# A change to a kernel

A Trainium2 kernel in raw Bass for eight cores. Each change is traced through the code before it is run; then its result is given, and at the end why.

## The inputs

The reference program's inputs, by name, type and shape, before any split over the cores:

~~~text
L0_attn_x: float32 [4, 2048, 2048]
L0_attn_w_qkv: float32 [2048, 6144]
L0_attn_w_g: float32 [2048, 2048]
L0_attn_w_proj: float32 [2048, 2048]
L0_attn_gn_weight: float32 [2048]
L0_attn_gn_bias: float32 [2048]
L0_ffn_simple_bias: float32 [2048]
L0_ffn_w_down: float32 [32, 2048]
L0_ffn_w_up: float32 [2048, 32]
L0_ffn_w_router: float32 [3, 2048]
L0_ffn_ln1_scale: float32 [2048]
L0_ffn_ln1_bias: float32 [2048]
L0_ffn_wq: float32 [2048, 2048]
L0_ffn_wk: float32 [2048, 2048]
L0_ffn_wv: float32 [2048, 2048]
L0_ffn_wo: float32 [2048, 2048]
L0_ffn_ln2_scale: float32 [2048]
L0_ffn_ln2_bias: float32 [2048]
L0_ffn_w_ff1: float32 [8192, 2048]
L0_ffn_w_ff2: float32 [2048, 8192]
~~~

## The kernel

This version passes the check below. Parts that the changes do not touch are left out, as marked.

~~~python
import numpy as np
import ml_dtypes
from contextlib import ExitStack
import concourse.bass as bass
import concourse.mybir as mybir
from concourse import bacc
from concourse.bass_utils import run_bass_kernel_spmd
F32 = mybir.dt.float32
BF16 = mybir.dt.bfloat16
I32 = mybir.dt.int32
U32 = mybir.dt.uint32
AF = mybir.ActivationFunctionType
ALU = mybir.AluOpType
AX = mybir.AxisListType
P = 128
BFDT = ml_dtypes.bfloat16
C = 2048
CT = 16
H = 16
EPS = 1e-5
SKIP = 1.0e6
LOG_EXP = "natural_log_exp_and_others"
U_RV, U_RKT, U_PJ, U_FV = 0, 16, 32, 48
U_RK, U_RQ, U_G, U_FQ, U_FK, U_WO = 64, 80, 96, 112, 128, 144
U_F1, U_F2, U_WD, U_N = 160, 224, 288, 289
# ... lines 26 to 30 left out
B_SEL = B_A0 + 17
def chunks(total, w=512):
    return [(o, min(w, total - o)) for o in range(0, total, w)]
class Role:
    def __init__(self, left, own, parts):
        self.L, self.OT = left, own
# ... lines 37 to 44 left out
        self.NR = len(parts)
# ... lines 46 to 49 left out
    def plan(self):
        self.plan_s0()
        self.plan_pieces()
        self.plan_ffn()
        self.plan_units()
    def plan_s0(self):
        L, TT = self.L, self.TT
        it = []
        def v(p, t):
            it.append(("V", p, t))
            if 1 <= t <= L:
                it.append(("S", p, t - 1))
# ... lines 62 to 95 left out
        def put(at, *x):
            extra.setdefault(min(at, len(gates) - 1), []).extend(x)
# ... lines 98 to 129 left out
    def plan_ffn(self):
# ... lines 131 to 162 left out
        for h in range(H):
            big = [x for x in ph[h + 1] if x[0] in ("FK", "FV")]
            T = 4 * len(big)
# ... lines 166 to 172 left out
    def plan_units(self):
        L, TT = self.L, self.TT
        un, self.umap = [], {}
        slot_of = {}
        def add(key, src, slot, rel):
            self.umap[key] = len(un)
            un.append((src, slot, rel))
# ... lines 180 to 198 left out
        for ct in range(CT):
# ... lines 200 to 214 left out
        def fv(g):
            for q in range(4):
                add(("FV", g, q), U_FV + g * 4 + q, vs[q], ("fp", self.fidx[("FV", g, TT - 1)]))
        def fk(h):
            add(("FK", h), U_FK + h, kk[h % 4], ("fp", self.fidx[("FK", h, len(self.all_ch) - 1)]))
# ... lines 220 to 229 left out
        for ct in range(CT):
            add(("WO", ct), U_WO + ct, s[k % 8], ("wo", (ct, self.NR - 1)))
            k += 1
        for q in range(4):
            for i in range(16):
                add(("F1", q * 16 + i), U_F1 + q * 16 + i, s[k % 8], ("f1", (q * 16 + i, self.NR - 1)))
                k += 1
            for ct in range(CT):
                add(("F2", q, ct), U_F2 + q * 16 + ct, s[k % 8], ("f2", (q, ct, self.NR - 1)))
                k += 1
        self.units = un
        def after(m):
            u = max(self.umap[x[:2]] for x in self.pieces[:m + 1] if x[0] in ("K", "Q", "G"))
            return u + 8
        ex = {}
        ex.setdefault(after(self.pidx[("R1",)]), []).append(("wup",))
        for st in range(self.OT):
            m = self.pidx[("R2", self.range_of[st])]
            if st >= 2:
                m = max(m, self.pidx[("TS", st - 2, 1)])
            ex.setdefault(after(m), []).append(("slot", st))
        self.rows = [(k, st) for st in range(self.OT) for k in ("x0", "s", "x1")]
        u = self.umap[("FK", 2)]
        for i, x in enumerate(self.rows):
            ex.setdefault(u + i // 2, []).append(("row",) + x)
        self.extra = ex
        GS = 4 * self.NR
        self.back = {}
        for g in range(3):
            for j in range(1, GS):
                a, e = (j - 1) * self.OT // (GS - 1), j * self.OT // (GS - 1)
                i = (g + 1) * GS + j
                self.back[(i // self.NR, i % self.NR)] = [(g, st) for st in range(a, e)]
        f1 = [(f, r) for r in range(self.NR) for f in range(4)]
        f1 += [(f, r) for f in range(4, 16) for r in range(self.NR)]
        self.ff = [("F1", f, r) for f, r in f1]
        for q in range(4):
            if q:
                self.ff += [("F1", f, r) for f in range(q * 16, q * 16 + 16) for r in range(self.NR)]
            for ct in range(CT):
                self.ff += [("F2", q, ct, r) for r in range(self.NR)]
        self.ffidx = {x: n for n, x in enumerate(self.ff)}
ROLES = [Role(0, 10, [4, 3, 3]), Role(10, 6, [3, 3])]
class Count:
    def __init__(self):
        self.full, self.known = False, {}
        self.now = {}
    def up(self, sem, key, n=1):
        self.now[sem] = self.now.get(sem, 0) + n
        self.known[sem, key] = self.now[sem]
        return n
    def at(self, sem, key):
        return self.known[sem, key] if self.full else 1
class Sems:
    def __init__(self, nc, es):
        self.nc, self.es, self.have = nc, es, {}
    def __getitem__(self, name):
        if name not in self.have:
            self.have[name] = self.es.enter_context(self.nc.semaphore("s_" + name))
        return self.have[name]
class Mem:
    def __init__(self, nc, tag):
        self.nc, self.tag, self.top = nc, tag, 16512
        self.peak = 0
    def new(self, name, shape, dtype):
        n = 1
        for s in shape[1:]:
            n *= s
        b = n * (2 if dtype == BF16 else 4)
        b = (b + 31) // 32 * 32
        t = self.nc.alloc_sbuf_tensor_at(self.tag + name, list(shape), dtype, offset=self.top)
        self.top += b
        self.peak = max(self.peak, self.top)
        assert self.top <= 229344, (name, self.top)
        return t
class Bufs:
    def __init__(self, nc, r, tag, ps):
        m = Mem(nc, tag)
        L, OT, TT, OWN, TK = r.L, r.OT, r.TT, r.OWN, r.TK
# ... lines 309 to 337 left out
        self.ring = [m.new(f"ring{i}", [P, C], BF16) for i in range(8)]
# ... lines 339 to 418 left out
        W = max(w for _, _, _, w in r.ranges)
# ... lines 420 to 431 left out
        if L:
            assert m.top <= z2
            m.top = z3d
            self.vg = [m.new(f"vg{i}", [P, TT, 512], BF16) for i in range(2)]
# ... lines 436 to 441 left out
            self.sts = m.new("sts", [P, C], BF16)
        m.top = x0
        self.x2 = m.new("x2", [P, CT, OWN], F32)
        assert m.top <= z2
        m.top = z2
        self.x2n = m.new("x2n", [P, CT, OWN], BF16)
        m.top = z3
        self.h = m.new("h", [P, 16, OWN], BF16)
        m.top = z3 + 4 * OWN * 2
        self.xr = [m.new(f"xr{i}", [P, OWN], BF16) for i in range(3)]
        self.xc = [m.new(f"xc{i}", [P, W], BF16) for i in range(3)]
        self.xq = [m.new(f"xq{i}", [P, W], BF16) for i in range(3)]
        ztb = m.top
        self.ta = [m.new(f"ta{i}", [P, 2, W], F32) for i in range(2)]
        self.ms = m.new("ms", [P, OWN], F32)
        self.rv = m.new("rv", [P, OWN], F32)
        m.top = z3 + 4 * OWN * 2
        self.tb = [m.new(f"tb{i}", [P, 2, W], BF16) for i in range(2)]
        assert m.top <= ztb
        m.top = z2
        self.sgb = m.new("sgb", [P, 4, OWN], BF16)
        self.xo = [m.new("xo0", [P, OT, 512], F32)]
        self.sv = m.new("sv", [P, OT, 512], BF16)
        assert m.top <= z3
        m.top = x0
        self.xo += [m.new(f"xo{g}", [P, OT, 512], F32) for g in range(1, 4)]
        self.peak = m.peak
class Body:
    def __init__(self, r, b, d, s, c):
        self.r, self.b, self.d, self.s, self.c = r, b, d, s, c
    def slot(self, key):
        return self.r.units[self.r.umap[key]][1]
    def wsem(self, key):
        return "w%d" % self.slot(key)
    def fvec(self, k, ct):
        return self.b.cf[:, F_VEC + k * CT + ct:F_VEC + k * CT + ct + 1]
    def fcol(self, k):
        return self.b.cf[:, k:k + 1]
    def bf(self, bank):
        return self.b.ps[bank][:].bitcast(BF16)
    def freed(self, m):
        kind = self.r.pieces[m][0]
        if kind in ("K", "Q"):
            return "pfd", m
        if kind in ("G", "MK", "RR", "PB", "PR"):
            return "pfa", m
        if kind == "TS":
            return ("tsa" if self.r.pieces[m][2] == 0 else "tsd"), m
        return "pfx", m
    def pe_s0(self, pe):
# ... lines 492 to 495 left out
        for x in r.s0:
            kind, t = x[0], x[-1]
            if kind == "T":
                pe.wait_ge(s["xn"], c.at("xn", t))
                if t:
                    pe.wait_ge(s["ta"], c.at("ta", t - 1))
                for k in range(8):
                    i = pe.transpose(self.bf(6)[:, k * P:(k + 1) * P],
                                     b.xt[t % r.NX][:, k * P:(k + 1) * P], eye)
                i.then_inc(s["tp"], c.up("tp", (t, 0)))
                if t:
                    pe.wait_ge(s["td"], c.at("td", t - 1))
                for k in range(8):
                    i = pe.transpose(self.bf(7)[:, k * P:(k + 1) * P],
                                     b.xt[t % r.NX][:, (k + 8) * P:(k + 9) * P], eye)
                i.then_inc(s["tp"], c.up("tp", (t, 1)))
                continue
            p = x[1]
# ... lines 514 to 527 left out
            if t == 0:
                for q in range(4):
                    w = (name, p, q)
                    pe.wait_ge(s[self.wsem(w)], c.at(self.wsem(w), w))
            pe.wait_ge(s["ta"], c.at("ta", t))
            pe.wait_ge(s["td"], c.at("td", t))
            if n >= 4:
# ... lines 535 to 541 left out
    def act_s0(self, act):
# ... lines 543 to 545 left out
        for t in range(r.TT):
# ... lines 547 to 552 left out
            if t:
                act.wait_ge(s["tp"], c.at("tp", (t - 1, 0)))
                act.activation(b.xn[:, 0:8, (t - 1) * P:t * P],
                               self.bf(6).rearrange("p (a n) -> p a n", n=P),
                               AF.Copy).then_inc(s["ta"], c.up("ta", t - 1))
            act.wait_ge(s["nm"], c.at("nm", t))
            act.wait_ge(s["rs"], c.at("rs", t))
            if t >= r.NX:
                act.wait_ge(s["tp"], c.at("tp", (t - r.NX, 1)))
                if t - r.NX >= r.L:
                    row = "row%d" % (t % r.NX)
# ... lines 564 to 566 left out
        t = r.TT
        act.wait_ge(s["tp"], c.at("tp", (t - 1, 0)))
        act.activation(b.xn[:, 0:8, (t - 1) * P:t * P],
                       self.bf(6).rearrange("p (a n) -> p a n", n=P),
                       AF.Copy).then_inc(s["ta"], c.up("ta", t - 1))
        act.wait_ge(s["rp0"], c.at("rp0", 2))
        act.activation(b.rp[:], b.lv[:], AF.Ln, bias=self.fcol(F_EPS1),
# ... lines 574 to 620 left out
    def dve_router(self, dve, k):
        r, b, s, c = self.r, self.b, self.s, self.c
        o, j = divmod(k, 2)
        x = (r.TT + o) % 3
        dve.wait_ge(s["x%d" % x], c.at("x%d" % x, ("r", o)))
        dve.wait_ge(s["dve"], c.at("dve", ("wd", j)))
        dve.scalar_tensor_tensor(b.w0[:], b.xb[x][:], b.mv[:, r.L + o, 0:1], b.wr[:, j, :],
                                 op0=ALU.subtract, op1=ALU.mult,
                                 accum_out=b.dl[:, j, o:o + 1]).then_inc(s["rt"], c.up("rt", k))
    def dve_s0(self, dve):
# ... lines 631 to 636 left out
        def stats(t):
            dve.wait_ge(s["x%d" % (t % 3)], c.at("x%d" % (t % 3), t))
            if t:
                dve.wait_ge(s["mv"], c.at("mv", t - 1))
            for k in range(4):
                i = dve.bn_stats(b.bn[:, k, :], b.xb[t % 3][:, k * 512:(k + 1) * 512])
            i.then_inc(s["dve"], c.up("dve", ("bn", t)))
            dve.wait_ge(s["dve"], c.at("dve", ("bn", t)))
            dve.bn_aggr(b.mv[:, t, :], b.bn[:]).then_inc(s["mv"], c.up("mv", t))
        def shift(t):
            dve.wait_ge(s["rs"], c.at("rs", t))
            dve.tensor_scalar(b.nm[:, t:t + 1], b.mv[:, t, 0:1], b.rs[:, t:t + 1], -1.0,
                              op0=ALU.mult, op1=ALU.mult).then_inc(s["nm"], c.up("nm", t))
# ... lines 650 to 652 left out
        for x in seq[:nt]:
            if x[0] == "T":
                t = x[1]
                dve.wait_ge(s["tp"], c.at("tp", (t, 1)))
                dve.tensor_copy(b.xn[:, 8:16, t * P:(t + 1) * P],
                                self.bf(7).rearrange("p (a n) -> p a n", n=P)
# ... lines 659 to 669 left out
        while n < len(r.groups):
            self.dve_group(dve, n)
            n += 1
            if n == first + 2:
                for j in range(2):
                    dve.wait_ge(s["wr"], c.at("wr", 2))
                    dve.tensor_tensor(b.wr[:, j, :], b.w0[:], b.wr[:, j, :],
                                      op=ALU.subtract).then_inc(s["dve"], c.up("dve", ("wd", j)))
            if n > first + 2 and k < 2 * r.OT:
                self.dve_router(dve, k)
# ... lines 680 to 685 left out
        ta, tb, tc = b.mt[:, 0, :], b.mt[:, 1, :], b.mt[:, 2, :]
        dve.wait_ge(s["rt"], c.at("rt", 2 * r.OT - 1))
        dve.tensor_scalar(ta, d1, 0.0, None, op0=ALU.is_ge).then_inc(s["dve"], c.up("dve", ("dm", 0)))
        dve.tensor_scalar(tb, d2, 0.0, None, op0=ALU.is_ge).then_inc(s["dve"], c.up("dve", ("dm", 1)))
        dve.tensor_tensor(tc, d2, d1, op=ALU.is_ge).then_inc(s["dve"], c.up("dve", ("dm", 2)))
        dve.wait_ge(s["dve"], c.at("dve", ("dm", 2)))
        dve.tensor_tensor(m0, ta, tb, op=ALU.mult).then_inc(s["dve"], c.up("dve", ("dm", 3)))
        dve.wait_ge(s["dve"], c.at("dve", ("dm", 3)))
        dve.tensor_tensor(ta, m0, tc, op=ALU.mult).then_inc(s["dve"], c.up("dve", ("dm", 4)))
        dve.wait_ge(s["dve"], c.at("dve", ("dm", 4)))
        dve.tensor_tensor(m1, tc, ta, op=ALU.subtract).then_inc(s["dve"], c.up("dve", ("dm", 5)))
        dve.wait_ge(s["dve"], c.at("dve", ("dm", 5)))
        dve.tensor_tensor(tb, m0, m1, op=ALU.add).then_inc(s["dve"], c.up("dve", ("dm", 6)))
        dve.wait_ge(s["dve"], c.at("dve", ("dm", 6)))
        dve.tensor_scalar(m2, tb, -1.0, 1.0, op0=ALU.mult, op1=ALU.add).then_inc(s["dve"], c.up("dve", ("dm", 7)))
        dve.wait_ge(s["dve"], c.at("dve", ("dm", 7)))
        dve.tensor_copy(b.m2[:, 0, 0:r.OT], m2).then_inc(s["dve"], c.up("dve", ("dm", 8)))
        k = 9
        for (t0, nt, _, _) in r.ranges:
# ... lines 705 to 712 left out
        for i, (t0, nt, _, _) in enumerate(r.ranges):
# ... lines 714 to 721 left out
        dve.wait_ge(s["cst"], c.at("cst", 1))
        dve.tensor_copy(c6[:, 0:r.OT, 3:4], rp.unsqueeze(2)).then_inc(s["dve"], c.up("dve", ("d6", 0)))
        dve.wait_ge(s["dve"], c.at("dve", ("d6", 0)))
        dve.tensor_tensor(b.mt[:, 1, :].unsqueeze(2), rp.unsqueeze(2), c6[:, 0:r.OT, 3:4],
                          op=ALU.subtract).then_inc(s["dve"], c.up("dve", ("d6", 1)))
        dve.wait_ge(s["dve"], c.at("dve", ("d6", 1)))
        dve.tensor_copy(c6[:, 0:r.OT, 4:5], b.mt[:, 1, :].unsqueeze(2)).then_inc(s["dve"], c.up("dve", ("d6", 2)))
        dve.wait_ge(s["dve"], c.at("dve", ("d6", 2)))
        dve.tensor_tensor(c6[:, 0:r.OT, 5:6], b.mt[:, 1, :].unsqueeze(2), c6[:, 0:r.OT, 4:5],
                          op=ALU.subtract).then_inc(s["dve"], c.up("dve", ("d6", 3)))
    def sp_s0(self, sp):
        r, b, d, s, c = self.r, self.b, self.d, self.s, self.c
# ... lines 734 to 739 left out
        def left_table(k):
            if k >= len(r.kgroups):
                return
            _, p, t = r.kgroups[k]
            if k >= 3:
                sp.wait_ge(s["ge"], c.at("ge", r.gidx[r.kgroups[k - 3]]))
            sp.dma_start(out=b.tk[k % 3][:], in_=d["tabk"][p, t]
                         ).then_inc(s["tk%d" % (k % 3)], c.up("tk%d" % (k % 3), k, 16))
# ... lines 748 to 755 left out
        for t in range(r.TT):
# ... lines 757 to 772 left out
            if r.L and t and nk < r.L:
                left_table(nk)
                nk += 1
        sp.wait_ge(s["tp"], c.at("tp", (r.TT - 1, 1)))
        for t in range(r.TT - r.NX, r.TT):
            sp.wait_ge(s["row%d" % (t % r.NX)], c.at("row%d" % (t % r.NX), t))
# ... lines 779 to 1053 left out
    def dve_bias(self, dve):
        b, s, c = self.b, self.s, self.c
        dve.wait_ge(s["sbr"], c.at("sbr", 1))
        dve.wait_ge(s["wup"], c.at("wup", 0))
        dve.tensor_copy(b.wup[32:33, :], b.stg[32:33, :]).then_inc(s["dve"], c.up("dve", ("ws", 0)))
        dve.tensor_copy(b.wup[64:65, :], b.stg[64:65, :]).then_inc(s["dve"], c.up("dve", ("ws", 1)))
        dve.wait_ge(s["dve"], c.at("dve", ("ws", 1)))
        dve.tensor_tensor(b.wup[64:65, :], b.stg[64:65, :], b.wup[64:65, :],
                          op=ALU.subtract).then_inc(s["dve"], c.up("dve", ("ws", 2)))
    def dve_ahead(self, dve, m):
        r, b, s, c = self.r, self.b, self.s, self.c
        kind, i = r.pieces[m][0], r.pieces[m][-1]
        if kind in ("PB", "PR", "RR"):
# ... lines 1067 to 1074 left out
            if last:
                dve.wait_ge(s["pc"], c.at("pc", last[-1]))
            for k in range(nt):
                dve.tensor_scalar(b.dg[k][:], b.cf[:, F_EYE:F_EYE + P], col[:, t0 + k:t0 + k + 1],
                                  None, op0=ALU.mult).then_inc(s["dg"], c.up("dg", (m, k)))
        elif kind == "R2":
            t0, nt, _, w = r.ranges[i]
# ... lines 1082 to 1106 left out
        c0, cw = r.own_ch[ch]
# ... lines 1108 to 1126 left out
        t0, nt, _, w = r.ranges[k]
# ... lines 1128 to 1134 left out
        def col(i):
            return b.sb6[:, 0:nt, i:i + 1]
        def to(t):
            return t[:, t0:t0 + nt].unsqueeze(2)
# ... lines 1139 to 1180 left out
    def sp_slots(self, sp):
        r, b, d, s, c = self.r, self.b, self.d, self.s, self.c
        m = r.pidx[("TS", r.OT - 1, 0)]
        sp.wait_ge(s["tsa"], c.at("tsa", m))
        sp.wait_ge(s["tsd"], c.at("tsd", m + 1))
        for k in range(4):
            sp.dma_start(out=d["xs"][:, k * 4 * r.OWN:(k + 1) * 4 * r.OWN].rearrange(
                "p (a n) -> p a n", n=r.OWN), in_=b.xs[:, k * 4:k * 4 + 4, :]
            ).then_inc(s["xsd"], c.up("xsd", k, 16))
# ... lines 1190 to 1222 left out
    def act_s3(self, act):
        r, b, s, c = self.r, self.b, self.s, self.c
        N = 4 * r.OT
# ... lines 1226 to 1240 left out
    def dve_s3(self, dve):
        r, b, s, c = self.r, self.b, self.s, self.c
        N = 4 * r.OT
# ... lines 1244 to 1262 left out
    def norm_steps(self):
        r = self.r
        st = [("s", ct, 0, r.OWN) for ct in range(CT)]
        return st + [("t", ct, c0, cw) for ct in range(CT) for c0, cw in r.all_ch]
    def norm_due(self, n):
        r = self.r
        each = 4 * len(r.all_ch)
        p, t = divmod(n, r.OT)
        if p == 0:
            return CT * (t + 1) // r.OT
        if p < 4:
            return CT + (p - 1) * each + each * (t + 1) // r.OT
        return CT + 3 * each + min(each, (n - 4 * r.OT + 2) // 2)
    def dve_norm(self, dve, k, x):
        r, b, s, c = self.r, self.b, self.s, self.c
        kind, ct, c0, cw = x
# ... lines 1279 to 1286 left out
        dve.scalar_tensor_tensor(t, t, self.fvec(LN1S, ct), sc, op0=ALU.mult, op1=ALU.mult
                                 ).then_inc(s["dn"], c.up("dn", k))
    def act_norm(self, act, k, x):
        b, s, c = self.b, self.s, self.c
        kind, ct, c0, cw = x
        t = b.xs[:, ct, :] if kind == "s" else b.xn[:, ct, c0:c0 + cw]
        act.wait_ge(s["dn"], c.at("dn", k))
        act.activation(t, t, AF.Identity, bias=self.fvec(LN1B, ct)).then_inc(s["an"], c.up("an", k))
    def sp_s3(self, sp):
        r, b, d, s, c = self.r, self.b, self.d, self.s, self.c
        N = 4 * r.OT
        def load(n):
            p, t = divmod(n, r.OT)
            x = n % 3
            if n >= 3:
                sp.wait_ge(s["yd"], c.at("yd", n - 3))
            sp.dma_start(out=b.xp[x][:], in_=d["x_all"][(r.L + t) * P:(r.L + t + 1) * P,
                                                       p * 512:(p + 1) * 512]
                         ).then_inc(s["xl%d" % x], c.up("xl%d" % x, n, 16))
# ... lines 1306 to 1318 left out
    def width(self, ap, k):
        return ap.shape_from_register(self.regs[k])
    def pe_regs(self, pe):
        r, b, s, c = self.r, self.b, self.s, self.c
        pe.wait_ge(s["dve"], c.at("dve", ("nr", 0)))
        self.regs = []
        for k in range(r.NR):
            val = pe.value_load(b.nreg[0:1, k:k + 1], min_val=1, max_val=r.ranges[k][3])
            reg = pe.shape_register(k)
            pe.move_shape([reg], [[(1, val)]])
            self.regs.append(reg)
# ... lines 1330 to 1350 left out
    def pe_qnorm(self, pe, n):
        r, b, s, c = self.r, self.b, self.s, self.c
        h, k = divmod(n, r.NR)
        cw = r.ranges[k][3]
        if n == 0:
            pe.wait_ge(s["pz"], c.at("pz", ("q", r.NR - 1)))
        pe.wait_ge(s["q2"], c.at("q2", n))
        pe.matmul(self.width(b.ps[2 + k][:, 0:cw], k), b.cb[:, B_SEL + 15 - h:B_SEL + 143 - h],
                  self.width(b.q2[n % 2][:, 0:cw], k), start=(h == 0), stop=(h == H - 1)
                  ).then_inc(s["qn"], c.up("qn", n))
    def act_q(self, act):
        r, b, s, c = self.r, self.b, self.s, self.c
        for n in range(H * r.NR):
            h, k = divmod(n, r.NR)
            _, _, c0, cw = r.ranges[k]
            act.wait_ge(s["fq"], c.at("fq", n))
            act.activation(b.q[:, h, c0:c0 + cw], b.ps[5 + n % 3][:, 0:cw], AF.Copy,
                           scale=float(P) ** -0.5).then_inc(s["qe"], c.up("qe", n))
            for i in range(self.norm_due(4 * r.OT + n - 1), self.norm_due(4 * r.OT + n)):
                self.act_norm(act, i, self.norm_steps()[i])
# ... lines 1371 to 1385 left out
    def pe_s4(self, pe):
# ... lines 1387 to 1393 left out
        for m, x in enumerate(r.fpieces):
# ... lines 1395 to 1423 left out
            else:
                h, ch = x[1], x[2]
                cw = r.all_ch[ch][1]
                pe.wait_ge(s["k2"], c.at("k2", r.fidx[("FK", h, ch)]))
                pe.matmul(ps[:, 0:cw], ones, b.k2[(h * nk + ch) % 2][:, 0:cw], start=True,
                          stop=True).then_inc(s["fp"], c.up("fp", m))
# ... lines 1430 to 1433 left out
    def rows_landed(self, e):
        s, c = self.s, self.c
        N = 4 * self.r.OT
        for x in range(3):
            n = max(q for q in range(N) if q % 3 == x)
            e.wait_ge(s["so%d" % x], c.at("so%d" % x, n))
            e.wait_ge(s["out%d" % x], c.at("out%d" % x, n))
    def ffreed(self, m):
        x = self.r.fpieces[m]
        if x[0] == "FK":
            return [("ke", m)]
        if x[0] == "FV":
            return [("fve", m)]
        return [("kmx", m)]
    def pe_tile(self, pe, ti, ones):
        r, b, s, c = self.r, self.b, self.s, self.c
        nk = len(r.all_ch)
        if ti < H * r.TL:
# ... lines 1452 to 1454 left out
            if i == 0:
                pe.wait_ge(s["ke"], c.at("ke", r.fidx[("FK", h, nk - 1)]))
                pe.wait_ge(s["pz"], c.at("pz", ("s4", 7)))
                pe.wait_ge(s["sqn"], c.at("sqn", ("q", r.NR - 1)))
                pe.wait_ge(s["ck"], c.at("ck", h))
            if ti >= 2:
                pe.wait_ge(s["ex"], c.at("ex", ti - 2))
            sc = self.width(b.ps[2 + ti % 2][:, 0:cw], k)
            pe.matmul(sc, b.fk[h % 2][:, j * P:(j + 1) * P], self.width(b.q[:, h, c0:c0 + cw], k),
# ... lines 1464 to 1471 left out
        _, _, c0, cw = r.ranges[k]
# ... lines 1473 to 1475 left out
        else:
            pe.wait_ge(s["ex"], c.at("ex", ti))
        if j == 0:
            if g >= 2:
# ... lines 1480 to 1488 left out
    def masked(self, i):
        k, j = self.r.tiles[i]
        return j >= self.r.L + self.r.ranges[k][0]
# ... lines 1492 to 1510 left out
        for k, (_, _, c0, cw) in enumerate(r.ranges):
# ... lines 1512 to 1547 left out
    def act_tile(self, act, ti):
        r, b, s, c = self.r, self.b, self.s, self.c
        if ti < H * r.TL:
# ... lines 1551 to 1555 left out
            act.activation(b.pb[ti % 6][:, 0:cw], b.ps[2 + ti % 2][:, 0:cw], AF.Exp
                           ).then_inc(s["ex"], c.up("ex", ti))
        ti -= 3
        if ti < 0:
# ... lines 1560 to 1564 left out
        cw = r.ranges[k][3]
# ... lines 1566 to 1573 left out
    def dve_s4(self, dve):
# ... lines 1575 to 1581 left out
        for what, x in self.ffn_steps():
# ... lines 1583 to 1589 left out
            if x[0] == "FK":
# ... lines 1591 to 1593 left out
                if h >= 2:
                    dve.wait_ge(s["k2"], c.at("k2", r.fidx[("FK", h - 2, ch)]))
                    dve.wait_ge(s["fs"], c.at("fs", (h - 1) * r.TL - 1))
                dve.tensor_copy(b.fk[h % 2][:, c0:c0 + cw], ps[:, 0:cw]).then_inc(s["ke"], c.up("ke", m))
# ... lines 1598 to 1622 left out
    def dve_tile(self, dve, ti):
        r, b, s, c = self.r, self.b, self.s, self.c
        tm = ti - 1
        if 0 <= tm < H * r.TL and self.masked(tm % r.TL):
# ... lines 1627 to 1629 left out
            p = b.pb[tm % 6][:, 0:cw]
            dve.wait_ge(s["ex"], c.at("ex", tm))
            dve.scalar_tensor_tensor(p, b.posb[:, c0:c0 + cw],
                                     b.cf[:, F_KCOL + o:F_KCOL + o + 1], p, op0=ALU.is_ge,
# ... lines 1634 to 1641 left out
        _, _, c0, cw = r.ranges[k]
# ... lines 1643 to 1646 left out
    def pe_s5(self, pe):
        r, b, s, c = self.r, self.b, self.s, self.c
        mean = b.cb[:, B_MEANC:B_MEANC + P]
        NR = r.NR
        pe.wait_ge(s["cx"], c.at("cx", H * NR - 1))
        steps = [(ct, k) for ct in range(CT) for k in range(NR)]
        for n, (ct, k) in enumerate(steps):
# ... lines 1654 to 1667 left out
    def pe_moments(self, pe, n, mean):
        r, b, s, c = self.r, self.b, self.s, self.c
        ct, k = divmod(n, r.NR)
        cw = r.ranges[k][3]
        pe.wait_ge(s["xq"], c.at("xq", n))
        if n == 0:
            pe.wait_ge(s["pz"], c.at("pz", ("s5", 7)))
        pe.matmul(self.width(b.ps[2 + k][:, 0:cw], k), mean, self.width(b.xc[n % 3][:, 0:cw], k),
                  start=(ct == 0), stop=(ct == CT - 1))
        pe.matmul(self.width(b.ps[5 + k][:, 0:cw], k), mean, self.width(b.xq[n % 3][:, 0:cw], k),
                  start=(ct == 0), stop=(ct == CT - 1)).then_inc(s["mo"], c.up("mo", n))
    def act_s5(self, act):
        r, b, s, c = self.r, self.b, self.s, self.c
        NR = r.NR
        for n in range(CT * NR):
            ct, k = divmod(n, NR)
            _, _, c0, cw = r.ranges[k]
            x2 = b.x2[:, ct, c0:c0 + cw]
            act.wait_ge(s["xe"], c.at("xe", n))
            if n >= 3:
                act.wait_ge(s["mo"], c.at("mo", n - 3))
            act.activation(b.xc[n % 3][:, 0:cw], x2, AF.Copy).then_inc(s["xc"], c.up("xc", n))
            act.activation(b.xq[n % 3][:, 0:cw], x2, AF.Square).then_inc(s["xq"], c.up("xq", n))
        for k in range(NR):
            _, _, c0, cw = r.ranges[k]
            rv = b.rv[:, c0:c0 + cw]
            act.wait_ge(s["vr"], c.at("vr", k))
            act.activation(rv, rv, AF.Ln, bias=self.fcol(F_EPS)).then_inc(s["act"], c.up("act", ("v1", k)))
            act.wait_ge(s["act"], c.at("act", ("v1", k)))
            act.activation(rv, rv, AF.Exp, scale=-0.5).then_inc(s["v2"], c.up("v2", k))
            for ct in range(CT):
                n, m = k * CT + ct, (k * CT + ct) // 2
                act.wait_ge(s["tb"], c.at("tb", m))
                act.activation(b.x2n[:, ct, c0:c0 + cw], b.tb[m % 2][:, ct % 2, 0:cw], AF.Identity,
                               bias=self.fvec(LN2B, ct), scale=self.fvec(LN2S, ct)
                               ).then_inc(s["n2"], c.up("n2", n))
    def dve_s5(self, dve):
        r, b, s, c = self.r, self.b, self.s, self.c
        NR = r.NR
        dve.wait_ge(s["act"], c.at("act", ("r1", H * NR - 1)))
        dve.wait_ge(s["cx"], c.at("cx", H * NR - 1))
        for k in range(2, 8):
            dve.memset(b.ps[k][:], 0.0).then_inc(s["pz"], c.up("pz", ("s5", k)))
        for n in range(CT * NR):
            ct, k = divmod(n, NR)
            _, _, c0, cw = r.ranges[k]
            dve.wait_ge(s["wo"], c.at("wo", (ct, k)))
            dve.wait_ge(s["xr%d" % (ct % 3)], c.at("xr%d" % (ct % 3), ct))
            dve.tensor_tensor(b.x2[:, ct, c0:c0 + cw], b.ps[n % 2][:, 0:cw],
                              b.xr[ct % 3][:, c0:c0 + cw], op=ALU.add).then_inc(s["xe"], c.up("xe", n))
        for k in range(NR):
            _, _, c0, cw = r.ranges[k]
            ms, rv = b.ms[:, c0:c0 + cw], b.rv[:, c0:c0 + cw]
            dve.wait_ge(s["mo"], c.at("mo", (CT - 1) * NR + k))
            dve.tensor_copy(ms, b.ps[2 + k][:, 0:cw]).then_inc(s["dve"], c.up("dve", ("vm", (k, 0))))
            dve.wait_ge(s["dve"], c.at("dve", ("vm", (k, 0))))
            dve.tensor_tensor(rv, ms, ms, op=ALU.mult).then_inc(s["dve"], c.up("dve", ("vm", (k, 1))))
            dve.wait_ge(s["dve"], c.at("dve", ("vm", (k, 1))))
            dve.tensor_tensor(rv, b.ps[5 + k][:, 0:cw], rv, op=ALU.subtract).then_inc(s["vr"], c.up("vr", k))
        for k in range(NR):
            _, _, c0, cw = r.ranges[k]
            ms, rv = b.ms[:, c0:c0 + cw], b.rv[:, c0:c0 + cw]
            dve.wait_ge(s["v2"], c.at("v2", k))
            for ct in range(0, CT, 2):
                n = (k * CT + ct) // 2
                ta, tb = b.ta[n % 2][:, :, 0:cw], b.tb[n % 2][:, :, 0:cw]
                dve.tensor_tensor(ta, b.x2[:, ct:ct + 2, c0:c0 + cw],
                                  ms.unsqueeze(1).broadcast_to([P, 2, cw]), op=ALU.subtract
                                  ).then_inc(s["dve"], c.up("dve", ("tA", n)))
                dve.wait_ge(s["dve"], c.at("dve", ("tA", n)))
                if n >= 2:
                    dve.wait_ge(s["n2"], c.at("n2", 2 * n - 3))
                dve.tensor_tensor(tb, ta, rv.unsqueeze(1).broadcast_to([P, 2, cw]), op=ALU.mult
                                  ).then_inc(s["tb"], c.up("tb", n))
    def sp_s4(self, sp):
        r, b, d, s, c = self.r, self.b, self.d, self.s, self.c
        for i, (k, st) in enumerate(r.rows):
            sp.wait_ge(s["gr" + k[0]], c.at("gr" + k[0], i))
            if k == "s":
                sp.dma_start(out=d["s_slot"][st * P:(st + 1) * P, :], in_=b.sts[:]
                             ).then_inc(s["gws"], c.up("gws", i, 16))
            else:
                c0 = int(k[1]) * 1024
                sp.dma_start(out=d["x_slot"][st * P:(st + 1) * P, c0:c0 + 1024], in_=b.stx[:]
                             ).then_inc(s["gwx"], c.up("gwx", i, 16))
    def sp_s5(self, sp):
        r, b, d, s, c = self.r, self.b, self.d, self.s, self.c
        for ct in range(CT):
            x = "xr%d" % (ct % 3)
            if ct >= 3:
                sp.wait_ge(s["xe"], c.at("xe", (ct - 3) * r.NR + r.NR - 1))
            else:
                sp.wait_ge(s["cx"], c.at("cx", H * r.NR - 1))
            sp.dma_start(out=b.xr[ct % 3][:], in_=d["xs"][:, ct * r.OWN:(ct + 1) * r.OWN]
                         ).then_inc(s[x], c.up(x, ct, 16))
    def pe_s6(self, pe):
        r, b, s, c = self.r, self.b, self.s, self.c
        eye = b.cb[:, B_EYE:B_EYE + P]
        pe.wait_ge(s["vr"], c.at("vr", r.NR - 1))
        for n, x in enumerate(r.ff):
            ps = b.ps[n % 6]
            k = x[-1]
            _, _, c0, cw = r.ranges[k]
            if n >= 6:
# ... lines 1772 to 1774 left out
            pe.wait_ge(s[self.wsem(w)], c.at(self.wsem(w), w))
            wt = b.ring[self.slot(w)]
            for kt in range(CT):
                if x[0] == "F1":
                    if x[1] == 0:
                        pe.wait_ge(s["n2"], c.at("n2", k * CT + kt))
                    rhs = b.x2n[:, kt, c0:c0 + cw]
                else:
                    if x[2] == 0:
                        f = r.ffidx[("F1", x[1] * 16 + kt, k)]
                        pe.wait_ge(s["ge1"], c.at("ge1", f))
                    rhs = b.h[:, kt, c0:c0 + cw]
# ... lines 1787 to 1797 left out
    def pe_back(self, pe, g, st, eye):
        r, b, s, c = self.r, self.b, self.s, self.c
        n = g * r.OT + st
        pe.wait_ge(s["sl7"], c.at("sl7", (g * 4 + 3, r.range_of[st])))
        if n >= 2:
            pe.wait_ge(s["yb"], c.at("yb", n - 2))
        for q in range(4):
            i = pe.transpose(self.bf(6 + n % 2)[:, q * P:(q + 1) * P],
                             b.sgb[:, q, st * P:(st + 1) * P], eye)
        i.then_inc(s["tb7"], c.up("tb7", n))
    def gfreed(self, n):
        x = self.r.ff[n]
        return ("ge1", n) if x[0] == "F1" else ("f2e", n)
# ... lines 1811 to 1826 left out
    def dve_s6(self, dve):
        r, b, s, c = self.r, self.b, self.s, self.c
        for n, x in enumerate(r.ff):
# ... lines 1830 to 1835 left out
            if x[1]:
                dve.wait_ge(s["f2e"], c.at("f2e", r.ffidx[("F2", x[1] - 1, x[2], k)]))
            dve.tensor_tensor(x2, b.ps[n % 6][:, 0:cw], x2, op=ALU.add).then_inc(s["f2e"], c.up("f2e", n))
            if x[1] == 3:
                for g, st in r.back.get(x[2:], []):
# ... lines 1841 to 1857 left out
    def sp_s7(self, sp):
# ... lines 1859 to 1862 left out
        for k in ("x", "s"):
            last = [i for i, x in enumerate(r.rows) if x[0][0] == k][-1]
            sp.wait_ge(s["gw" + k], c.at("gw" + k, last))
        for g in range(4):
            if g:
                sp.wait_ge(s["sl7"], c.at("sl7", (g * 4 - 1, r.NR - 1)))
            for k, (t0, nt, _, _) in enumerate(r.ranges):
                if g:
                    sp.wait_ge(s["lx%d" % k], c.at("lx%d" % k, g - 1))
                sp.dma_start(out=b.xo[g][:, t0:t0 + nt, :], in_=xrow[:, t0:t0 + nt, g * 512:(g + 1) * 512]
                             ).then_inc(s["lx%d" % k], c.up("lx%d" % k, g, 16))
            for k, (t0, nt, _, _) in enumerate(r.ranges):
                if g:
                    sp.wait_ge(s["yb"], c.at("yb", (g - 1) * r.OT + t0 + nt - 1))
                sp.dma_start(out=b.sv[:, t0:t0 + nt, :], in_=srow[:, t0:t0 + nt, g * 512:(g + 1) * 512]
                             ).then_inc(s["ls%d" % k], c.up("ls%d" % k, g, 16))
    def pool_units(self, pool):
        r, b, d, s, c = self.r, self.b, self.d, self.s, self.c
        last = {}
        for u, (src, slot, rel) in enumerate(r.units):
            for x in r.extra.get(u, []):
                self.pool_extra(pool, x)
            if u == 4:
                pool.wait_ge(s["xn"], c.at("xn", 4))
            if slot in last:
                f = last[slot]
                pool.wait_ge(s[f[0]], c.at(*f))
            w = "w%d" % slot
            key = [k for k, v in r.umap.items() if v == u][0]
            pool.dma_start(out=b.ring[slot][:], in_=d["wu"][src]).then_inc(s[w], c.up(w, key, 16))
            last[slot] = rel
        self.limit = pool.to_reg(r.OWN * 4 - 1)
        self.rows_landed(pool)
        for g in range(4):
            self.pool_store(pool, g)
        pool.wait_ge(s["oo"], c.at("oo", (3, r.OT - 1)))
    def pool_extra(self, pool, x):
        r, b, d, s, c = self.r, self.b, self.d, self.s, self.c
        if x[0] == "wup":
            pool.wait_ge(s["dve"], c.at("dve", ("slc", 0)))
            pool.memset(b.wup[:], 0.0).then_inc(s["wz"], c.up("wz", 0))
            pool.wait_ge(s["wz"], c.at("wz", 0))
            pool.dma_start(out=b.wup[0:32, :], in_=d["wupT"]).then_inc(s["wup"], c.up("wup", 0, 16))
            return
        if x[0] == "row":
            self.pool_row(pool, x[1], x[2])
            return
        st = x[1]
        g = "xg%d" % (st % 2)
        pool.wait_ge(s["dve"], c.at("dve", ("ix", r.range_of[st])))
        if st == 0:
            for q in range(r.NX):
                row = "row%d" % ((r.TT - 1 - q) % r.NX)
                pool.wait_ge(s[row], c.at(row, r.TT - 1 - q))
        if st >= 2:
            pool.wait_ge(s["pc"], c.at("pc", r.pidx[("TS", st - 2, 1)]))
        pool.indirect_dma_start(
            out=b.xg[st % 2][:], out_offset=None, in_=d["xn_rows"][0:r.OWN, :],
            in_offset=bass.IndirectOffsetOnAxis(ap=b.gx[:, st:st + 1], axis=0)
        ).then_inc(s[g], c.up(g, st, 16))
    def pool_row(self, pool, k, st):
        r, b, d, s, c = self.r, self.b, self.d, self.s, self.c
        i = r.rows.index((k, st))
        same = [j for j in range(i) if r.rows[j][0][0] == k[0]]
        if same:
# ... lines 1928 to 1943 left out
    def pool_store(self, pool, g):
        r, b, d, s, c = self.r, self.b, self.d, self.s, self.c
        for st in range(r.OT):
            pool.wait_ge(s["y7"], c.at("y7", g * r.OT + st))
            pool.indirect_dma_start(
                out=d["out"][0:r.OWN, :].rearrange("t (k n) -> (t k) n", n=512),
                out_offset=bass.IndirectOffsetOnAxis(ap=b.oi[:, g, st:st + 1], axis=0),
                in_=b.xo[g][:, st, :], in_offset=None, bounds_check=self.limit, oob_is_err=False
            ).then_inc(s["oo"], c.up("oo", (g, st), 16))
    def pe(self, pe):
        self.pe_s0(pe)
        self.pe_s1(pe)
        self.pe_s3(pe)
        self.pe_q(pe)
        self.pe_s4(pe)
        self.pe_s5(pe)
        self.pe_s6(pe)
    def act(self, act):
        self.act_s0(act)
        self.act_s1(act)
        self.act_s3(act)
        self.act_q(act)
        self.act_s4(act)
        self.act_s5(act)
        self.act_s6(act)
    def dve(self, dve):
        self.dve_s0(dve)
        self.dve_s1(dve)
        self.dve_s3(dve)
        self.dve_q(dve)
        self.dve_s4(dve)
        self.dve_s5(dve)
        self.dve_s6(dve)
    def sp(self, sp):
        r, s, c = self.r, self.s, self.c
        self.sp_s0(sp)
        self.sp_s1(sp)
        self.sp_s3(sp)
        self.sp_s4(sp)
        self.sp_s5(sp)
        self.sp_s7(sp)
        for x in range(3):
            n = max(q for q in range(4 * r.OT) if q % 3 == x)
            sp.wait_ge(s["out%d" % x], c.at("out%d" % x, n))
        sp.wait_ge(s["oo"], c.at("oo", (3, r.OT - 1)))
    def pool(self, pool):
        self.pool_units(pool)
def program(counts):
    nc = bacc.Bacc("TRN2", target_bir_lowering=False)
    with ExitStack() as es:
        def inp(n, shape, dt=F32):
            return nc.dram_tensor(n, shape, dt, kind="ExternalInput").ap()
        def tmp(n, shape, dt=BF16):
            return nc.dram_tensor(n, shape, dt, kind="Internal").ap()
        d = {
            "x_all": inp("x_all", [2048, C]), "wu": inp("wu", [U_N, P, C]),
            "cf": inp("cf", [P, F_N]), "cb": inp("cb", [P, B_N], BF16),
            "tabf": inp("tabf", [H, P, 4 * 1280], BF16),
            "tabk": inp("tabk", [4, 10, P, 2, 512], BF16),
            "wr": inp("wr", [3, C]), "wupT": inp("wupT", [32, C]), "sbias": inp("sbias", [1, C]),
            "role": inp("role", [1, 1], I32),
            "xn_rows": tmp("xn_rows", [1280, C]), "s_rows": tmp("s_rows", [1280, C]),
            "xs": tmp("xs_rows", [P, CT * 1280]),
            "x_slot": tmp("x_slot", [1280, C], F32), "s_slot": tmp("s_slot", [1280, C]),
            "out": nc.dram_tensor("out_own", [1280, C], F32, kind="ExternalOutput").ap(),
        }
        ps = [es.enter_context(nc.psum_tensor(f"ps{k}", [P, 512], F32)) for k in range(8)]
        s = Sems(nc, es)
        bodies = [Body(r, Bufs(nc, r, t, ps), d, s, cn)
                  for r, t, cn in zip(ROLES, ("a_", "b_"), counts)]
        block = es.enter_context(nc.Block())
        def pick(e):
            return e.If(e.value_load(d["role"], min_val=0, max_val=1) == 0)
        @block.tensor
        def _(e):
            with pick(e):
                bodies[0].pe(e)
            with e.Else():
                bodies[1].pe(e)
            e.nop()
        @block.scalar
        def _(e):
            with pick(e):
                bodies[0].act(e)
            with e.Else():
                bodies[1].act(e)
            e.nop()
        @block.vector
        def _(e):
            with pick(e):
                bodies[0].dve(e)
            with e.Else():
                bodies[1].dve(e)
            e.nop()
        @block.sync
        def _(e):
            with pick(e):
                bodies[0].sp(e)
            with e.Else():
                bodies[1].sp(e)
            e.nop()
        @block.gpsimd
        def _(e):
            with pick(e):
                bodies[0].pool(e)
            with e.Else():
                bodies[1].pool(e)
            e.nop()
    return nc
def build():
    counts = [Count(), Count()]
    program(counts)
    for c in counts:
        c.full, c.now = True, {}
    return program(counts)
def unit_cols(w):
    n = w.shape[1] // P
    return w.reshape(CT, P, n, P).transpose(2, 1, 0, 3).reshape(n, P, C)
def unit_rows(w):
    return w.reshape(4, 4, P, 4, 512).transpose(3, 0, 2, 1, 4).reshape(16, P, C)
# ... lines 2064 to 2069 left out
    wu = np.empty((U_N, P, C), np.float32)
# ... lines 2071 to 2088 left out
def tables(role):
# ... lines 2090 to 2096 left out
    sign = np.tile(np.concatenate([np.ones(64), -np.ones(64)]), H)
    def cs(t):
        sc = dim_scale[None, pair] ** (t[:, None] / 512.0)
        a = t[:, None] * inv_freq[None, pair]
        return np.cos(a) * sc, np.sin(a) * sc
# ... lines 2102 to 2137 left out
    up = (np.arange(P)[:, None] <= np.arange(P)[None, :])
# ... lines 2139 to 2162 left out
    for core in range(8):
# ... lines 2164 to 2170 left out
def kernel(**inputs):
    nc = build()
    res = run_bass_kernel_spmd(nc, host_inputs(inputs), core_ids=list(range(8)))
    out = np.empty((4, 2048, C), np.float32)
    for core in range(8):
        r = ROLES[core % 2]
        out[core // 2, r.L * P:r.L * P + r.OWN] = res.results[core]["out_own"][0:r.OWN]
    return out
~~~

## The check

Each version is built for the chip and then run in the instruction-level simulator with its race detector on. The run must end, and the outputs must be finite and agree with the reference within bounds. A version can fail by a data race, a semaphore race, a deadlock, NaN or inf, wrong values, a read of memory that it has not written, or a refusal by the build. The simulator fills memory that was never written with NaN and refuses most reads of bytes that still belong to an earlier tile. The race detector takes semaphore waits and drains, with what follows from them, as order. Queue order serves between TensorE's matmuls and transposes, except in the row-tile case below; on another engine it does not order a compute instruction's write after an earlier compute instruction's read, whatever the distance. It also counts as data races, when nothing orders them, two engines on one PSUM bank and 32-partition quadrant, reads included; two matmuls from different row tiles of one tiling mode into one bank and quadrant; and two Pool instructions in which different Q7 cores both read or both write the same 16 partitions, the cores being counted from each operand's start partition. A wait on an engine's compute instruction covers its earlier compute instructions. Most reads of SBUF or PSUM bytes last written under another tensor's name are refused, padding included.

## Change 1, to the kernel above

~~~diff
--- before.py
+++ after.py
@@ -252,6 +252,19 @@
         u = self.umap[("FK", 2)]
         for i, x in enumerate(self.rows):
             ex.setdefault(u + i // 2, []).append(("row",) + x)
+        self.early = [U_F1 + u for u in range(128) if u % 8 < 5] if L else []
+        room = []
+        if L:
+            for p in range(1, 4):
+                room += [(("RKT", p, 3), 5), (("RV", p, 3), 3)]
+            room += [(("Q", h), 1) for h in range(0, H, 2)] + [(("G", ct), 1) for ct in range(0, CT, 2)]
+            room += [(("FK", h), 4) for h in (4, 5, 6, 8, 9, 10, 12, 13, 14, 15)]
+        i = 0
+        for key, n in room:
+            for _ in range(n):
+                ex.setdefault(self.umap[key] + 1, []).append(("cast", i))
+                i += 1
+        assert i == len(self.early)
         self.extra = ex
         GS = 4 * self.NR
         self.back = {}
@@ -457,6 +470,8 @@
         self.rv = m.new("rv", [P, OWN], F32)
         m.top = z3 + 4 * OWN * 2
         self.tb = [m.new(f"tb{i}", [P, 2, W], BF16) for i in range(2)]
+        self.tp = m.new("tp", [P, 2, W], F32)
+        self.tq = m.new("tq", [P, 2, W], BF16)
         assert m.top <= ztb
         m.top = z2
         self.sgb = m.new("sgb", [P, 4, OWN], BF16)
@@ -1697,8 +1712,13 @@
             act.activation(rv, rv, AF.Exp, scale=-0.5).then_inc(s["v2"], c.up("v2", k))
             for ct in range(CT):
                 n, m = k * CT + ct, (k * CT + ct) // 2
-                act.wait_ge(s["tb"], c.at("tb", m))
-                act.activation(b.x2n[:, ct, c0:c0 + cw], b.tb[m % 2][:, ct % 2, 0:cw], AF.Identity,
+                if self.on_pool(m):
+                    act.wait_ge(s["tq"], c.at("tq", m))
+                    src = b.tq
+                else:
+                    act.wait_ge(s["tb"], c.at("tb", m))
+                    src = b.tb[self.turn(m) % 2]
+                act.activation(b.x2n[:, ct, c0:c0 + cw], src[:, ct % 2, 0:cw], AF.Identity,
                                bias=self.fvec(LN2B, ct), scale=self.fvec(LN2S, ct)
                                ).then_inc(s["n2"], c.up("n2", n))
     def dve_s5(self, dve):
@@ -1730,13 +1750,17 @@
             dve.wait_ge(s["v2"], c.at("v2", k))
             for ct in range(0, CT, 2):
                 n = (k * CT + ct) // 2
-                ta, tb = b.ta[n % 2][:, :, 0:cw], b.tb[n % 2][:, :, 0:cw]
+                if self.on_pool(n):
+                    continue
+                u = self.turn(n)
+                ta, tb = b.ta[u % 2][:, :, 0:cw], b.tb[u % 2][:, :, 0:cw]
                 dve.tensor_tensor(ta, b.x2[:, ct:ct + 2, c0:c0 + cw],
                                   ms.unsqueeze(1).broadcast_to([P, 2, cw]), op=ALU.subtract
                                   ).then_inc(s["dve"], c.up("dve", ("tA", n)))
                 dve.wait_ge(s["dve"], c.at("dve", ("tA", n)))
-                if n >= 2:
-                    dve.wait_ge(s["n2"], c.at("n2", 2 * n - 3))
+                if u >= 2:
+                    before = [q for q in range(n) if not self.on_pool(q)][-2]
+                    dve.wait_ge(s["n2"], c.at("n2", 2 * before + 1))
                 dve.tensor_tensor(tb, ta, rv.unsqueeze(1).broadcast_to([P, 2, cw]), op=ALU.mult
                                   ).then_inc(s["tb"], c.up("tb", n))
     def sp_s4(self, sp):
@@ -1750,6 +1774,32 @@
                 c0 = int(k[1]) * 1024
                 sp.dma_start(out=d["x_slot"][st * P:(st + 1) * P, c0:c0 + 1024], in_=b.stx[:]
                              ).then_inc(s["gwx"], c.up("gwx", i, 16))
+    def on_pool(self, n):
+        return n % 3 == 2
+    def turn(self, n):
+        return sum(not self.on_pool(q) for q in range(n))
+    def pool_s5(self, pool):
+        r, b, s, c = self.r, self.b, self.s, self.c
+        last = None
+        for k in range(r.NR):
+            _, _, c0, cw = r.ranges[k]
+            pool.wait_ge(s["v2"], c.at("v2", k))
+            for ct in range(0, CT, 2):
+                n = (k * CT + ct) // 2
+                if not self.on_pool(n):
+                    continue
+                tp, tq = b.tp[:, :, 0:cw], b.tq[:, :, 0:cw]
+                if last is not None:
+                    pool.wait_ge(s["tq"], c.at("tq", last))
+                pool.tensor_tensor(tp, b.x2[:, ct:ct + 2, c0:c0 + cw],
+                                   b.ms[:, c0:c0 + cw].unsqueeze(1).broadcast_to([P, 2, cw]),
+                                   op=ALU.subtract).then_inc(s["tp2"], c.up("tp2", n))
+                pool.wait_ge(s["tp2"], c.at("tp2", n))
+                if last is not None:
+                    pool.wait_ge(s["n2"], c.at("n2", 2 * last + 1))
+                pool.tensor_tensor(tq, tp, b.rv[:, c0:c0 + cw].unsqueeze(1).broadcast_to([P, 2, cw]),
+                                   op=ALU.mult).then_inc(s["tq"], c.up("tq", n))
+                last = n
     def sp_s5(self, sp):
         r, b, d, s, c = self.r, self.b, self.d, self.s, self.c
         for ct in range(CT):
@@ -1884,12 +1934,20 @@
                 self.pool_extra(pool, x)
             if u == 4:
                 pool.wait_ge(s["xn"], c.at("xn", 4))
+            if u == r.umap[("F1", 8)]:
+                self.pool_s5(pool)
             if slot in last:
                 f = last[slot]
                 pool.wait_ge(s[f[0]], c.at(*f))
             w = "w%d" % slot
             key = [k for k, v in r.umap.items() if v == u][0]
-            pool.dma_start(out=b.ring[slot][:], in_=d["wu"][src]).then_inc(s[w], c.up(w, key, 16))
+            if src in r.early:
+                if src == r.early[0]:
+                    pool.wait_ge(s["cast"], c.at("cast", len(r.early) - 1))
+                pool.dma_start(out=b.ring[slot][:], in_=d["wf"][r.early.index(src)]
+                               ).then_inc(s[w], c.up(w, key, 16))
+            else:
+                pool.dma_start(out=b.ring[slot][:], in_=d["wu"][src]).then_inc(s[w], c.up(w, key, 16))
             last[slot] = rel
         self.limit = pool.to_reg(r.OWN * 4 - 1)
         self.rows_landed(pool)
@@ -1898,6 +1956,10 @@
         pool.wait_ge(s["oo"], c.at("oo", (3, r.OT - 1)))
     def pool_extra(self, pool, x):
         r, b, d, s, c = self.r, self.b, self.d, self.s, self.c
+        if x[0] == "cast":
+            pool.dma_start(out=d["wf"][x[1]], in_=d["wu"][r.early[x[1]]]
+                           ).then_inc(s["cast"], c.up("cast", x[1], 16))
+            return
         if x[0] == "wup":
             pool.wait_ge(s["dve"], c.at("dve", ("slc", 0)))
             pool.memset(b.wup[:], 0.0).then_inc(s["wz"], c.up("wz", 0))
@@ -2005,6 +2067,7 @@
             "xn_rows": tmp("xn_rows", [1280, C]), "s_rows": tmp("s_rows", [1280, C]),
             "xs": tmp("xs_rows", [P, CT * 1280]),
             "x_slot": tmp("x_slot", [1280, C], F32), "s_slot": tmp("s_slot", [1280, C]),
+            "wf": tmp("wf", [80, P, C]),
             "out": nc.dram_tensor("out_own", [1280, C], F32, kind="ExternalOutput").ap(),
         }
         ps = [es.enter_context(nc.psum_tensor(f"ps{k}", [P, 512], F32)) for k in range(8)]
~~~

### Trace

1. The hunks, in order.
- `plan_units`: `self.early` (role b only), `room`, extras `("cast", i)`.
- `Bufs`: `tp` [P,2,W] F32 and `tq` [P,2,W] BF16, after `tb` and below `ztb`.
- `act_s5`: source is `b.tq` or `b.tb[turn % 2]`, waits on `tq` or `tb`.
- `dve_s5`: skips Pool's pairs, reindexes `ta`/`tb`, new `n2` wait.
- `on_pool`, `turn`, `pool_s5`: two Pool `tensor_tensor` per third pair, semaphores `tp2`, `tq`, `n2`, `v2`.
- `pool_units`: calls `pool_s5` at unit `("F1", 8)`; early units load from `wf` after the `cast` wait.
- `pool_extra`: DRAM-to-DRAM cast `wu` to `wf`.
- `program`: `wf` [80,P,C] BF16.

2. Do the counts agree with `assert i == len(self.early)`? Role b: 128 units, 5 of each 8, gives 80. Room: 3 × (5+3) = 24, `Q` 8, `G` 8, and 10 × 4 = 40 for `FK`, total 80. Role a: `room` is empty and `early` is empty, 0 = 0. The adds for `RKT`, `RV`, `Q` and `G` are in left-out lines, so those keys are not checked here.

3. Is `wf` read before it is written? The first early unit to load is source 160, `("F1", 0)`, equal to `early[0]`. Its wait is `c.at("cast", 79)` = 80 × 16 = 1280, the total of all casts, so no partial mixture can meet it. The last cast is attached at `umap[("FK", 15)] + 1`, which comes before `F1`, as the `WO` units lie between. Later early loads follow that wait on the same issuer. The cast from F32 to BF16 is issued from GpSimd, where the Trainium skill's DMA page puts casting DMAs. Closed.

4. Can the Pool hold the others up for ever? `pool_s5` runs after `F1` 0..7 were issued, and all `WO` units before them. `v2` needs `vr`, which needs the moments and `WO`. Pool n=2 waits on no `n2`; n=5 waits on `n2` of index 5, the second half of pair 2, which ACT gives after `tq` 2. DVE n=3 has u=2, `before` = 0, waits `n2` 1; n=4 has `before` = 1, waits `n2` 3. Each wait points to an earlier pair, and ACT takes pairs in order. `F1` 8 loads late, but no `n2` needs it. No cycle.

5. Are `tp` and `tq` reused safely among themselves? Pool waits on `tq` of `last` before it rewrites `tp`, on `tp2` before it reads `tp`, and on `n2` of `2 * last + 1` before it rewrites `tq`. ACT waits on `tq` for pair m. Widths are the same `cw` in write and read. For `tb`, slots by `turn` alternate with the waits of step 4. Closed. Both Pool operands start on partition 0, in SBUF, so the Q7 cores keep their own partitions.

6. Are Pool's inputs ready, and is a later write ordered? `x2` and `ms` are written on DVE before `vr`, and `rv` by ACT before `v2`; Pool waits on `v2` k. The later F2 write of `x2` and the `h` writes over this area follow PE's waits on `n2`, which follow `tq`. With the ff order, every range's f=0 matmul precedes f≥4, the chunks that overlap these buffers. Closed.

7. What lay in the bytes of `tp` and `tq`? Role a: OWN = 1280, and parts 4, 3, 3 give W = 512. From z3 + 4·OWN·2: `xr` takes 3 × 2560 = 7680; `xc0` 7680–8704, `xc1` 8704–9728, `xc2` 9728–10752, then `xq`, ending at 13824. Overlay: `tb` 0–4096, `tp` 4096–8192, `tq` 8192–10240. The `ztb` assert holds. Role b (OWN 768, W 384): `xc1` 5376–6144; `tp` 3072–6144, `tq` 6144–7680, limit 9216. It holds also.

8. Is PE done reading `xc` when Pool writes? Role a, last moments: n=45 (k=0), 46 (k=1), 47 (k=2), using `xc[0]`, `xc[1]`, `xc[2]`. DVE's first statistics trip waits `c.at("mo", (CT - 1) * NR + k)` with k=0, so `mo` 45, then issues `vr` 0. ACT waits `vr` 0, then gives `v2` 0. Pool waits `c.at("v2", 0)` and writes `tp`, then `tq`, for n=2. That chain covers moments up to 45 only; 46 and 47 come after on PE.

9. Does another wait cover 46 and 47? ACT's queue before `v2` 0 holds the production of `xc`/`xq` 47, which precedes PE's read and does not follow it. Pool's ring waits before `F1` 8 reach `("wo", (15, 2))`, the projection for n=47; `pe_moments(47)` needs `xq` 47, which needs `xe` 47, which needs that same `wo`. So it is later than the wait's event. The left-out lines in `pe_s5` cannot reverse this, as the printed waits force it. Pool n=2 has no `n2` wait, since `last` is None.

10. How did DVE's own `tb` writes stay safe? Its first loop runs through all k, waiting on `mo` 45, 46 and 47, before the second loop writes `tb`. Pool has taken only `v2` of k=0 and misses that. So `tq` bytes 8192–10240 are written while matmul 47 may read `xc[2]` from 9728, and matmul 46 may read `xc[1]` at 8704–9728. The register width is at least 1, so the first columns overlap for certain.

11. Role b likewise: n=31 (k=1) reads `xc[1]` at 5376–6144; Pool's `tp` write for n=2 covers 3072–6144 (cw 384) after `v2` 0, which follows only `mo` 30. Same hole. The Trainium skill's overview says unsynchronised engine accesses to the same memory are a hazard, and no semaphore joins these two.

12. Weighing: the casts, counts, ring and buffer turns hold. The unordered write of `tp`/`tq` over `xc` still owed to the last moments exists in both roles on every schedule, as far as order goes, even if timing rarely corrupts data. The detector judges order by waits, so a data race between PE's read and Pool's write is the expected first failure.

Verdict before the run: it fails with a data race (chance of passing: 5 in 100).

### Result

The version failed with a data race.

~~~text
RaceCondition: Single-core race (core 0)
WRITE(a_tq_200) without proper synchronization with prior op READ(a_xc1_188) which is PE instruction #9426, but this WRITE is only synchronized with PE instructions through #9425.
Prior Instruction I-12592 :  PE Matmult wait:S[s_xq]>=47 out=[dt.float32@ps3_set:[[512, 128], [1, 384]]$shape1] in=[dt.bfloat16@a_xc1_188_set:[[512, 128], [1, 384]]$shape1, dt.bfloat16@a_cb_50_set+896:[[1376, 128], [1, 128]]] start_tensor_calc=False stop_tensor_calc=True tile_size=(128, 128) tile_position=(0, 0) 
Current Instruction I-55487 :  PL TensorTensor wait:S[s_tp2]>=1 out=[dt.bfloat16@a_tq_200_set:[[1024, 128], [1, 1024]]] in=[dt.float32@a_tp_199_set:[[1024, 128], [1, 1024]], dt.float32@a_rv_196_set:[[1280, 128], [0, 2], [1, 512]]] op=AluOpType.mult  update:S[s_tq]++1
~~~

## Trying a fix

Steps 8 to 10 found it: `tp2` >= 1 marks the `tq` write as pair 2; `xq` >= 47 and `ps3` mark the read of `xc1` as moment 46. `v2` 0 covers only `mo` 45. Pool must wait for the last `mo`, which also covers `xc2` and role b's `tp`.

~~~diff
--- before.py
+++ after.py
@@ -1781,4 +1781,5 @@
     def pool_s5(self, pool):
         r, b, s, c = self.r, self.b, self.s, self.c
+        pool.wait_ge(s["mo"], c.at("mo", CT * r.NR - 1))
         last = None
         for k in range(r.NR):
~~~

The wait reaches the final `mo` count, 48 in role a and 32 in role b, so every moment matmul precedes Pool's first write. The moments need `WO` units, all issued before `F1` 8, so no cycle arises, and no later `mo` increment is printed. No space is added. The remaining risk is a fault hidden so far, chiefly role b's casts into `wf`, or a left-out line that also uses `tq` or `cast`. Chance of passing: 88 in 100.

The patched version passed the check.

The pass confirms that the missing order behind the last moments was the failure and that no second fault lay behind it in the check; the patched version was not run on a chip. The patch cures the fault. It gives up the overlap of role a's first subtraction into `tp` with moments 46 and 47, since of `xc` and `xq` it meets only `xc[0]`, last read by moment 45; there the wait could stand before the first write of `tq` instead.

## Why change 1 failed

The rule is the check's: a wait on an engine's compute instruction covers its earlier compute instructions, not its later ones, and only waits or drains, with what follows from them, order a Pool write behind a PE read. Before the change no printed Pool compute instruction wrote over `xc`, so none needed that order for these bytes.

The Trainium skill's overview calls unsynchronised access to one memory a real hazard, so a chip could get a wrong mean; whether timing ever produces it is not known.

The trace in hindsight. Step 8 decided it. Step 9 rightly found no other wait, but the printed waits force that for moment 47 only; for 46 it depends on left-out lines of `pe_s5`, so its "The left-out lines in `pe_s5` cannot reverse this" says too much, and it is the message that shows 46 uncovered.

Step 10 is false in its account of how "DVE's own `tb` writes" stay safe: by step 7's bytes `tb` is 0–4096 and `xc` begins at 7680, so in role a they never meet. In role b `tb` ends at 3072 and `xc` begins at 4608. Step 10 also gives matmul 46's read as "`xc[1]` at 8704–9728"; k=1 has at most 384 columns, so it ends at 9472.

Step 6's `h` claim and step 3's place of `FK` 15 lean on left-out lines. The failing run's message names role a only. The patched version passed with the wait in the code of both roles, which agrees with step 11 but does not test role b's overlap alone.

To carry over. When a change overlays new buffers on bytes that another engine reads, check that the order before the first write covers that engine's last read of those bytes, whichever range that read belongs to.
